# A change to a kernel

A Trainium2 kernel in Tile for eight cores. Each change is traced through the code before it is run; then its result is given, and at the end why.

## The inputs

From the reference program:

~~~python
kernel_name = 'mk_perceiver_d1_seqx_r4_036f2e'
~~~

The reference program's inputs, by name, type and shape, before any split over the cores:

~~~text
x: bfloat16 [1, 128, 512]
ctx_2048: bfloat16 [1, 12544, 512]
mask_BxSxS2_ff0: bfloat16 [1, 128, 12544]
L0_xattn_wq: bfloat16 [512, 512]
L0_xattn_bq: bfloat16 [512]
L0_xattn_wk: bfloat16 [512, 512]
L0_xattn_bk: bfloat16 [512]
L0_xattn_wv: bfloat16 [512, 512]
L0_xattn_bv: bfloat16 [512]
L0_xattn_wo: bfloat16 [512, 512]
L0_xattn_bo: bfloat16 [512]
L0_attn_Wq: bfloat16 [512, 256]
L0_attn_Wk: bfloat16 [512, 256]
L0_attn_Wkg1: bfloat16 [512, 16]
L0_attn_Wkg2: bfloat16 [16, 256]
L0_attn_bkg2: bfloat16 [256]
L0_attn_Wv: bfloat16 [512, 512]
L0_attn_Wg: bfloat16 [512, 512]
L0_attn_bg: bfloat16 [512]
L0_attn_Wo: bfloat16 [512, 512]
L0_ffn_gate_w: bfloat16 [16, 512]
L0_ffn_wg: bfloat16 [16, 512, 256]
L0_ffn_wu: bfloat16 [16, 512, 256]
L0_ffn_wd: bfloat16 [16, 256, 512]
~~~

## The kernel

This version passes the check below. Parts that the changes do not touch are left out, as marked.

~~~python
from contextlib import ExitStack
import concourse.bass as bass
import concourse.tile as tile
from concourse import mybir
F32 = mybir.dt.float32
BF16 = mybir.dt.bfloat16
ALU = mybir.AluOpType
ACTF = mybir.ActivationFunctionType
AX = mybir.AxisListType
ENG = mybir.EngineType
MAGIC = 12582912.0
SHIFT = 50.0
NK = 1568
NT = 13
KT = [(i * 128, 128) for i in range(12)] + [(1536, 32)]
LEAD = 4
GROUPS = [list(range(8))]
A8 = ("core_a", "core_b", "hbm")
SET_EXPLN = "natural_log_exp_and_others"
SET_TANH = "exp_and_others"
def input_shard_spec():
    return {
# ... lines 23 to 36 left out
def kernel(tc: tile.TileContext, ins: dict, outs: list) -> None:
    nc = tc.nc
    V, S, P, G = nc.vector, nc.scalar, nc.tensor, nc.gpsimd
    SY = nc.sync
    out = outs[0]
    pid = nc.partition_id()
    with ExitStack() as es:
# ... lines 44 to 51 left out
        def ct(shape, dt, name):
            if name not in made:
                made[name] = const.tile(shape, dt, name=name)
            return made[name]
        rot = {"i": 0, "wide": True}
        def ps(shape, dt):
            if rot["wide"]:
                rot["i"] += 1
                k = rot["i"] % 8
                if k < 4:
                    return s_pool.tile(shape, dt, name="pt", tag=f"s{k}")
                if k < 6:
                    return o_pool.tile(shape, dt, name="pt", tag=f"o{k - 4}")
            return wk_ps.tile(shape, dt, name="pt", tag="w")
        x_bf = ct([128, 512], BF16, "x_bf")
        wn = {nm: ct([128, 4, 512], BF16, nm + "_n") for nm in ("wq", "wo")}
# ... lines 68 to 74 left out
        def load_w(eng, nm):
            eng.dma_start(wn[nm][:], ins["L0_xattn_" + nm].rearrange("(a p) c -> p a c", p=128))
        def load_ctxT(a, b):
            t = ct([128, 4, b - a], BF16, f"ctxT{a}")
            SY.dma_start_transpose(t[:], ctx[a:b, :])
            cparts.append((a, b, t))
        def cT(k0, n):
            for a, b, t in cparts:
                if a <= k0 < b:
                    return t[:, :, k0 - a : k0 - a + n]
# ... lines 85 to 123 left out
        ewd = ct([128, 2, 2, 512], BF16, "ewd")
# ... lines 125 to 130 left out
        G.affine_select(out=ident[:], in_=ident[:], compare_op=ALU.is_equal, fill=0.0, base=0, pattern=[[-1, 128]], channel_multiplier=1)
# ... lines 132 to 139 left out
        G.affine_select(out=triu[:], in_=triu[:], compare_op=ALU.is_ge, fill=0.0, base=0, pattern=[[1, 128]], channel_multiplier=-1)
        sel32 = ct([128, 32], BF16, "sel32")
# ... lines 142 to 155 left out
        G.affine_select(out=mask4[:], in_=mask4[:], compare_op=ALU.is_ge, fill=0.0, base=0, pattern=[[-32, 4]], channel_multiplier=1)
        G.affine_select(out=mask4[:], in_=mask4[:], compare_op=ALU.is_ge, fill=0.0, base=31, pattern=[[32, 4]], channel_multiplier=-1)
        G.tensor_tensor(qsel[:], a16[:, 0:16].unsqueeze(1).to_broadcast([128, 4, 16]), mask4[:].unsqueeze(2).to_broadcast([128, 4, 16]), ALU.mult)
        G.tensor_copy(amat[:].rearrange("p (b t) -> p b t", t=16), a16[:, 0:16].unsqueeze(1).to_broadcast([128, 8, 16]))
        def ln_stats(src, n):
            st = tmp.tile([n, 6], F32, name="lnst", tag="lnst")
            V.bn_stats(st[:], src)
            mv = tmp.tile([n, 2], F32, name="lnmv", tag="lnmv")
            V.bn_aggr(mv[:], st[:])
            rs = tmp.tile([n, 1], F32, name="lnrs", tag="lnrs")
            S.activation(rs[:], mv[:, 1:2], ACTF.Ln, bias=1e-5)
            S.activation(rs[:], rs[:], ACTF.Exp, scale=-0.5)
            return mv, rs
        def absmax(dst, src):
            V.tensor_reduce(out=dst, in_=src, axis=AX.X, op=ALU.max, apply_absolute_value=True)
        def scale_inv(s, inv):
            V.tensor_scalar(s, s, 1.0 / 127.0, 1e-8, ALU.mult, ALU.max)
            V.reciprocal(inv, s)
        def quant2(dst, t, eng=None):
            (eng or V).tensor_scalar(dst, t, MAGIC, 127.0, ALU.subtract, ALU.min)
        def evac_clip(dst, src):
            V.tensor_scalar(dst, src, -127.0, None, ALU.max)
        def transpose_w(wnat, wT, kc, ev):
            pt = ps([128, 4, 128], BF16)
            for a in range(4):
                P.transpose(pt[:, a, :], wnat[:, a, kc * 128 : (kc + 1) * 128], ident[:])
            ev(wT[:, kc, :].rearrange("p (a q) -> p a q", a=4), pt[:])
        KTt = ct([128, 4, NK], BF16, "KTt")
        em = ct([128, 13, 128], BF16, "em")
        bcol = ct([128, 8], F32, "bcol")
        def stage_em(g):
            if g < 3:
                S.activation(em[:, 4 * g : 4 * g + 4, :], mkT[:, 4 * g : 4 * g + 4, :], ACTF.Exp)
            else:
                pm = ps([128, 128], BF16)
                P.transpose(pm[:], m_tail[:].rearrange("p g k -> p (g k)"), ident[:])
                S.activation(em[:, 12, :], pm[:], ACTF.Exp)
        def mm_K(t):
            k0, n = KT[t]
            pt = ps([128, 4, 128], F32)
            for g in range(4):
                for kc in range(4):
                    P.matmul(pt[:, g, :n], wT["wk"][:, kc, g * 128 : (g + 1) * 128], cT(k0, n)[:, kc, :], start=(kc == 0), stop=(kc == 3))
            return pt
        def ev_K(t, pt, eng=None):
            k0, n = KT[t]
            if eng is S:
                for g in range(4):
                    S.activation(KTt[:, g, k0 : k0 + n], pt[:, g, :n], ACTF.Identity, bias=bcol[:, 4 + g : 5 + g])
                return
            V.tensor_tensor(KTt[:, :, k0 : k0 + n], pt[:, :, :n], bcol[:, 4:8].unsqueeze(2).to_broadcast([128, 4, n]), ALU.add)
        def mm_V(t):
            k0, n = KT[t]
            pt = ps([128, 16, 32], F32)
            P.matmul(pt[:n].rearrange("p h d -> p (h d)"), ones_r[:, :n], bvo[:, 0, :], start=True, stop=False)
            for kc in range(4):
                P.matmul(pt[:n].rearrange("p h d -> p (h d)"), cT(k0, n)[:, kc, :], wT["wv"][:, kc, :], start=False, stop=(kc == 3))
            return pt
        def ev_V(t, pt, eng=None):
            k0, n = KT[t]
            if eng is S:
                S.copy(Vt[:n, t, :, 0:32], pt[:n])
            else:
                V.tensor_tensor(Vt[:n, t, :, 0:32], pt[:n], bv_b[:n].rearrange("p (h d) -> p h d", d=32), ALU.add)
        mbad = ct([128, 4], F32, "mbad")
        msum = ct([128, 4], F32, "msum")
        mmax = ct([128, 512], BF16, "mmax")
        mcl = ct([128, 512], BF16, "mcl")
        def mask_gap(c):
            src, n = (mkT[:, 4 * c : 4 * c + 4, :].rearrange("p a q -> p (a q)"), 512) if c < 3 else (m_tail[:, 0, :], 32)
            V.tensor_scalar(mcl[:, :n], src, -40.0, -250.0, ALU.min, ALU.max)
            S.activation(mcl[:, :n], mcl[:, :n], ACTF.Square, bias=145.0, accum_out=msum[:, c : c + 1])
        def mask_max():
            mv3 = mkT[:].rearrange("p (c a) q -> p c (a q)", c=3)
            V.tensor_tensor(mmax[:], mv3[:, 0], mv3[:, 1], ALU.max)
            V.tensor_tensor(mmax[:], mmax[:], mv3[:, 2], ALU.max)
            V.tensor_tensor(mmax[:, :32], mmax[:, :32], m_tail[:, 0, :], ALU.max)
            V.tensor_reduce(out=mbad[:, 0:1], in_=mmax[:], axis=AX.X, op=ALU.max)
        pt = ps([128, 128], F32)
        for _ in range(44):
            P.matmul(pt[:], ident[:], ident[:], start=True, stop=True)
        sw_o = ct([128, 4], F32, "sw_o")
        iw_o = ct([128, 4], F32, "iw_o")
        wot = ct([128, 4, 512], F32, "wot")
        woz = ct([128, 4, 512], BF16, "woz")
        sw_q = ct([128, 4], F32, "sw_q")
        iw_q = ct([128, 4], F32, "iw_q")
# ... lines 243 to 248 left out
        sx = ct([128, 1], F32, "sx")
        ix = ct([128, 1], F32, "ix")
        def wq_scale(a):
            S.activation(wqt[:, a, :], wn["wq"][:, a, :], ACTF.Copy, scale=iw_q[:, a : a + 1], bias=MAGIC)
        pK0 = mm_K(0)
        pt = ps([128, 8], BF16)
        P.transpose(pt[:], brow[:], ident[:8, :8])
        mv, rs = ln_stats(x_bf[:], 128)
        V.tensor_scalar(xn[:], x_bf[:], mv[:, 0:1], rs[:], ALU.subtract, ALU.mult)
        V.tensor_copy(bcol[:], pt[:])
        absmax(sx[:], xn[:])
        scale_inv(sx[:], ix[:])
        ev_K(0, pK0, S)
        V.tensor_scalar(xn[:], xn[:], ix[:], MAGIC, ALU.mult, ALU.add)
        quant2(xq[:], xn[:])
        for a in range(2):
            absmax(sw_q[:, a : a + 1], wn["wq"][:, a, :])
        scale_inv(sw_q[:, 0:2], iw_q[:, 0:2])
        ev_K(1, mm_K(1), S)
        ev_K(2, mm_K(2), S)
        wq_scale(0)
        wq_scale(1)
        for a in range(2, 4):
            absmax(sw_q[:, a : a + 1], wn["wq"][:, a, :])
        scale_inv(sw_q[:, 2:4], iw_q[:, 2:4])
        G.tensor_scalar(wqt[:, 2, :], wn["wq"][:, 2, :], iw_q[:, 2:3], MAGIC, ALU.mult, ALU.add)
        V.tensor_scalar(wqt[:, 3, :], wn["wq"][:, 3, :], iw_q[:, 3:4], MAGIC, ALU.mult, ALU.add)
        for a in (0, 1, 3, 2):
            quant2(wqz[:, a, :], wqt[:, a, :])
        pK3 = mm_K(3)
        pt = ps([128, 4, 128], BF16)
        for a in range(4):
            P.transpose(pt[:, a, :], xq[:, a * 128 : (a + 1) * 128], ident[:])
        evac_clip(xqT[:], pt[:])
        pt = ps([128, 128], F32)
        P.matmul(pt[:], sx[:].to_broadcast([128, 128]), identf[:], start=True, stop=True)
        V.tensor_copy(sxb[:], pt[:])
        ev_K(3, pK3, S)
        ev_V(0, mm_V(0), S)
        ev_V(1, mm_V(1), S)
        ev_V(2, mm_V(2), S)
        for kc in range(4):
            transpose_w(wqz, wT["wq"], kc, evac_clip)
        stage_em(0)
        stage_em(1)
        pV3 = mm_V(3)
        for a in range(2):
            absmax(sw_o[:, a : a + 1], wn["wo"][:, a, :])
        ev_V(3, pV3, S)
        stage_em(2)
        pq = ps([128, 4, 128], F32)
        for g in range(4):
            for kc in range(4):
                P.matmul(pq[:, g, :], wT["wq"][:, kc, g * 128 : (g + 1) * 128], xqT[:, kc, :], start=(kc == 0), stop=(kc == 3))
        qf = ct([128, 4, 128], F32, "qf")
        QT = ct([128, 4, 128], BF16, "QT")
        for g in range(4):
            V.scalar_tensor_tensor(qf[:, g, :], pq[:, g, :], sw_q[:, g : g + 1], sxb[:], ALU.mult, ALU.mult)
            S.activation(QT[:, g, :], qf[:, g, :], ACTF.Identity, bias=bcol[:, g : g + 1])
        stage_em(3)
        pK4 = mm_K(4)
        ev_K(4, pK4)
        rot["wide"] = False
        scale = float(1.0 / (32.0 ** 0.5))
        o_ps = [o_pool.tile([128, 264], F32, name=f"o_ps{i}", tag=f"o{i}") for i in range(2)]
        prs = [ct([128, 4, 4, 128], BF16, f"pr{i}") for i in range(2)]
        VB = ct([128, 4, 4, 33], BF16, "VB")
        G.tensor_copy(VB[:, :, :, 32], mask4[:].unsqueeze(1).to_broadcast([128, 4, 4]))
        def stage_PV(t):
            k0, n = KT[t]
            pr = prs[t % 2]
            for j in range(4):
                for g in range(4):
                    h = 4 * g + j
                    P.matmul(
                        o_ps[h // 8][:, (h % 8) * 33 : (h % 8) * 33 + 33],
                        pr[:, j, g, :],
                        Vt[:, t, h, :],
                        start=(t == 0 and j == 0 and g % 2 == 0),
                        stop=False,
                        skip_group_check=True,
                    )
        def tail_PV():
            for j in range(4):
                for b in range(2):
                    P.matmul(
                        o_ps[b][:].rearrange("p (g j d) -> p g j d", g=2, j=4)[:, :, j, :],
                        prT[:, j, :],
                        VB[:, j, 2 * b : 2 * b + 2, :],
                        start=False,
                        stop=(j == 3),
                        skip_group_check=True,
                    )
        def wo_inv(a):
            scale_inv(sw_o[:, a : a + 2], iw_o[:, a : a + 2])
        def wo_q1(a):
            G.tensor_scalar(wot[:, a, :], wn["wo"][:, a, :], iw_o[:, a : a + 1], MAGIC, ALU.mult, ALU.add)
        def wo_q2(a):
            quant2(woz[:, a, :], wot[:, a, :], G)
        def wo_q3(a):
            V.tensor_scalar(woz[:, a, :], woz[:, a, :], -127.0, None, ALU.max)
            SY.dma_start_transpose(wT["wo"][:, :, a * 128 : (a + 1) * 128], woz[:, a, :])
        prT = ct([128, 4, 128], BF16, "prT")
        swoq = ct([128, 128], F32, "swoq")
        xbq = ct([128, 128], F32, "xbq")
        def fill_xb():
            pt = ps([128, 128], F32)
            for g in range(4):
                q = slice(32 * g, 32 * g + 32)
                P.matmul(pt[q, :], ones_r[:, 0:32], bvo[:, 1, g * 128 : (g + 1) * 128], start=True, stop=False, tile_position=(0, 32 * g))
                P.matmul(pt[q, :], selp[:], x_bf[:, g * 128 : (g + 1) * 128], start=False, stop=True, tile_position=(0, 32 * g))
            S.copy(xbq[:], pt[:])
        gateT = ct([128, 4, 16], BF16, "gateT")
        wkg = ct([128, 4, 32], BF16, "wkg")
        wkg1T = ct([16, 512], BF16, "wkg1T")
        def fill_misc1():
            pt = ps([128, 128], F32)
            for g in range(4):
                P.matmul(pt[32 * g : 32 * g + 32, :], sw_o[:, g : g + 1].to_broadcast([128, 32]), identf[:], start=True, stop=True, tile_position=(0, 32 * g))
            S.copy(swoq[:], pt[:])
        def fill_misc2():
            pt = ps([128, 4, 16], BF16)
            for a in range(4):
                P.transpose(pt[:, a, :], gate_n[:, a * 128 : (a + 1) * 128], ident[:16, :16])
            S.copy(gateT[:], pt[:])
        def fill_misc4():
            pt = ps([16, 4, 128], BF16)
            for a in range(4):
                P.transpose(pt[:, a, :], wkg1[:, a, :], ident[:])
            S.copy(wkg1T[:], pt[:].rearrange("p a c -> p (a c)"))
        def fill_misc3():
            pt = ps([128, 4, 32], F32)
            for a in range(4):
                P.matmul(pt[:, a, :], wkg1T[:, a * 128 : (a + 1) * 128], wkg2[:], start=True, stop=True)
            S.copy(wkg[:], pt[:])
        bkc = ct([32, 1], F32, "bkc")
        bgc = ct([64, 1], F32, "bgc")
        onesc = ct([128, 1], F32, "onesc")
        G.memset(onesc[:], 1.0)
        ones64 = ct([64, 1], F32, "ones64")
        G.memset(ones64[:], 1.0)
        mvv = ct([128, 4], F32, "mvv")
        def fill_small1():
            G.tensor_copy(bkc[:], bkg2[:])
            G.tensor_copy(bgc[:], bg_c[:])
            V.tensor_reduce(out=mvv[:], in_=gvg[:, :, 0, :], axis=AX.X, op=ALU.add)
            G.tensor_scalar(mvv[:], mvv[:], 1.0 / 64, None, ALU.mult)
        def fill_small2():
            G.tensor_tensor(gvg[:, :, 0, :], gvg[:, :, 0, :], mvv[:].unsqueeze(2).to_broadcast([128, 4, 64]), ALU.subtract)
        wo_inv(0)
        wo_q1(0)
        wo_q2(0)
        wo_q1(1)
        fillers = {
            0: lambda: (absmax(sw_o[:, 2:3], wn["wo"][:, 2, :]), wo_q2(1)),
            1: lambda: (absmax(sw_o[:, 3:4], wn["wo"][:, 3, :]), wo_inv(2), wo_q1(2)),
            2: lambda: (wo_q3(0), wo_q3(1), wo_q2(2)),
            3: lambda: wo_q1(3),
            4: lambda: wo_q2(3),
            5: lambda: (wo_q3(2), wo_q3(3)),
            7: fill_small1,
            8: fill_small2,
        }
        pieces = []
        def add_tile(u):
            k0, n = KT[u]
            box = {}
            def piece_K(g):
                if g == 0:
                    box["K"] = ps([128, 4, 128], F32)
                for kc in range(4):
                    P.matmul(box["K"][:, g, :n], wT["wk"][:, kc, g * 128 : (g + 1) * 128], cT(k0, n)[:, kc, :], start=(kc == 0), stop=(kc == 3))
                if g == 3:
                    return lambda: ev_K(u, box["K"])
            def piece_V(kc):
                if kc == 0:
                    box["V"] = ps([128, 16, 32], F32)
                P.matmul(box["V"][:n].rearrange("p h d -> p (h d)"), cT(k0, n)[:, kc, :], wT["wv"][:, kc, :], start=(kc == 0), stop=(kc == 3))
                if kc == 3:
                    ev_V(u, box["V"])
            def piece_VB():
                pv = ps([128, 4, 32], F32)
                for g in range(4):
                    P.matmul(pv[32 * g : 32 * g + 32].rearrange("p j d -> p (j d)"), ones_r[:, 0:32], bvo[:, 0, g * 128 : (g + 1) * 128], start=True, stop=False, tile_position=(0, 32 * g), skip_group_check=True)
                for kc in range(4):
                    for g in range(4):
                        P.matmul(pv[32 * g : 32 * g + 32].rearrange("p j d -> p (j d)"), cT(k0, n)[:, kc, :], wT["wv"][:, kc, g * 128 : (g + 1) * 128], start=False, stop=(kc == 3), tile_position=(0, 32 * g), skip_group_check=True)
                V.tensor_tensor(VB[:, :, :, 0:32], pv[:].unsqueeze(2).to_broadcast([128, 4, 4, 32]), mask4[:].unsqueeze(1).unsqueeze(3).to_broadcast([128, 4, 4, 32]), ALU.mult)
            pieces.extend([lambda g=g: piece_K(g) for g in range(4)])
            if u == NT - 1:
                pieces.append(piece_VB)
            else:
                pieces.extend([lambda k=k: piece_V(k) for k in range(4)])
        for u in range(LEAD, NT):
            add_tile(u)
        flat = pieces[4:]
        n_loop = NT - 1
        total = len(flat)
        for t in range(n_loop):
            k0, n = KT[t]
            pr = prs[t % 2]
            sps = [s_pool.tile([128, 4, 128], F32, name="pt", tag=f"s{j}") for j in range(4)]
            for g in range(4):
                for j in range(4):
                    P.matmul(sps[j][:, g, :], KTt[32 * j : 32 * j + 32, g, k0 : k0 + n], QT[32 * j : 32 * j + 32, g, :], start=True, stop=True)
            def ex(j):
                S.activation(pr[:, j], sps[j][:], ACTF.Exp, bias=-SHIFT, scale=scale)
            def mul(j):
                (G if j == 0 else V).tensor_tensor(pr[:, j], pr[:, j], em[:, t, :].unsqueeze(1).to_broadcast([n, 4, 128]), ALU.mult)
            cnt = (total * (t + 1)) // n_loop - (total * t) // n_loop
            done = {"i": 0}
            def run(upto):
                while done["i"] < cnt * upto // 4 and flat:
                    f = flat.pop(0)()
                    done["i"] += 1
                    if f:
                        f()
            ex(0)
            run(1)
# ... lines 468 to 479 left out
            if t in fillers:
                fillers[t]()
        k0, n = KT[NT - 1]
        sps = [s_pool.tile([128, 128], F32, name="pt", tag=f"s{j}") for j in range(4)]
        for g in range(4):
            for j in range(4):
                P.matmul(sps[j][32 * g : 32 * g + 32, :], KTt[32 * j : 32 * j + 32, g, k0 : k0 + n], QT[32 * j : 32 * j + 32, g, :], start=True, stop=True, tile_position=(32 * j, 32 * g), skip_group_check=True)
        for j in range(4):
            S.activation(prT[:, j, :], sps[j][:], ACTF.Exp, bias=-SHIFT, scale=scale)
        for b in range(2):
            V.tensor_tensor(prT[:, 2 * b : 2 * b + 2], prT[:, 2 * b : 2 * b + 2], em[:, 12, :].unsqueeze(1).to_broadcast([128, 2, 128]), ALU.mult)
        wtile = wk_ps.tile([128, 128], F32, name="pt", tag="w")
        def warm(n):
            for _ in range(n):
                P.matmul(wtile[:], ident[:], ident[:], start=True, stop=True, skip_group_check=True)
        stage_PV(NT - 2)
        warm(6)
        tail_PV()
        o_sb = ct([128, 528], BF16, "o_sb")
        S.activation(o_sb[:, 0:264], o_ps[0][:], ACTF.Copy, bias=1e-30)
        V.tensor_scalar(o_sb[:, 264:528], o_ps[1][:], 1e-30, None, ALU.add)
        ats.close()
        tps = es.enter_context(tc.psum_pool(name="tps", bufs=6))
        def ps(shape, dt):
            return tps.tile(shape, dt, name="pt", tag="t")
        def a2a(dst, src):
            with tc.collective(replica_groups=GROUPS, shared_outs=[dst[:]], sems=1) as cc:
                inc = cc.remote_dma_broadcast_einops(dst[:], src[:], remote_sem=cc.sems[0], rearrange="R (S t) f -> S (R t) f", sizes={"S": 8})
                cc.wait_inc(cc.sems[0], inc, acquire=[dst[:]])
        def gather(dst, src):
            with tc.collective(replica_groups=GROUPS, shared_outs=[dst[:]], sems=1) as cc:
                inc = cc.remote_dma_broadcast_einops(dst[:], src[:], remote_sem=cc.sems[0], repeat="R p f -> S p R f")
                cc.wait_inc(cc.sems[0], inc, acquire=[dst[:]])
        def quad_sum(rx, n):
            pt = ps([128, n], F32)
            for g in range(4):
                P.matmul(pt[32 * g : 32 * g + 32, :], sel32[:], rx[:, g * n : (g + 1) * n], start=True, stop=True, tile_position=(0, 32 * g))
            return pt
        def tail(safe):
            o_rx = ct([128, 528], BF16, "o_rx")
            a2a(o_rx, o_sb)
            if safe is None:
                for c in range(4):
                    mask_gap(c)
                warm(12)
            po = quad_sum(o_rx, 132)
            if safe is None:
                fill_xb()
                fill_misc1()
            warm(8)
            po = po[:].rearrange("p (h d) -> p h d", d=33)
            rl = ct([128, 4], F32, "rl")
            oo = ct([128, 128], F32, "oo")
            V.reciprocal(rl[:], po[:, :, 32])
            V.tensor_tensor(oo[:].rearrange("p (h d) -> p h d", d=32), po[:, :, 0:32], rl[:].unsqueeze(2).to_broadcast([128, 4, 32]), ALU.mult)
            so = ct([128, 1], F32, "so")
            io = ct([128, 1], F32, "io")
            so4 = ct([128, 4], F32, "so4")
            absmax(so[:], oo[:])
            V.tensor_scalar(so4[:], mask4[:], so[:], None, ALU.mult)
            pt = ps([128, 4], F32)
            P.matmul(pt[:], amat[:], so4[:], start=True, stop=True)
            if safe is None:
                fill_misc2()
                fill_misc4()
            else:
                warm(8)
            V.tensor_reduce(out=so[:], in_=pt[:], axis=AX.X, op=ALU.max)
            scale_inv(so[:], io[:])
            V.tensor_scalar(oo[:], oo[:], io[:], MAGIC, ALU.mult, ALU.add)
            oq = ct([128, 128], BF16, "oq")
            quant2(oq[:], oo[:])
            warm(8)
            oqT = ct([128, 128], BF16, "oqT")
            pt = ps([128, 128], BF16)
            P.transpose(pt[:], oq[:], ident[:])
            evac_clip(oqT[:], pt[:])
            if safe is None:
                fill_misc3()
            else:
                warm(4)
            pt = ps([128, 128], F32)
            for kc in range(4):
                for g in range(4):
                    P.matmul(pt[32 * g : 32 * g + 32, :], oqT[:, 32 * kc : 32 * kc + 32], wT["wo"][:, kc, g * 128 : (g + 1) * 128], start=(kc == 0), stop=(kc == 3), tile_position=(0, 32 * g), skip_group_check=True)
            x1 = ct([128, 128], F32, "x1")
            V.scalar_tensor_tensor(x1[:], pt[:], so[:], swoq[:], ALU.mult, ALU.mult)
            V.tensor_tensor(x1[:], x1[:], xbq[:], ALU.add)
            def ln_gather(src, nm):
                st = ct([128, 6], F32, nm + "st")
                V.bn_stats(st[:], src[:])
                st4 = ct([128, 4, 6], F32, nm + "st4")
                V.tensor_tensor(st4[:], mask4[:].unsqueeze(2).to_broadcast([128, 4, 6]), st[:].unsqueeze(1).to_broadcast([128, 4, 6]), ALU.mult)
                warm(8)
                pt = ps([128, 24], F32)
                P.matmul(pt[:], amat[:], st4[:].rearrange("p g s -> p (g s)"), start=True, stop=True)
                mv = ct([128, 2], F32, nm + "mv")
                V.bn_aggr(mv[:], pt[:])
                rs = ct([128, 1], F32, nm + "rs")
                S.activation(rs[:], mv[:, 1:2], ACTF.Ln, bias=1e-5)
                S.activation(rs[:], rs[:], ACTF.Exp, scale=-0.5)
                nrm = ct([128, 128], BF16, nm + "n")
                warm(14)
                V.tensor_scalar(nrm[:], src[:], mv[:, 0:1], rs[:], ALU.subtract, ALU.mult)
                pt = ps([128, 4, 32], BF16)
                P.transpose(pt[:].rearrange("p g u -> p (g u)"), nrm[:], ident[:])
                if nm == "n2":
                    S.preload_act_table_set(SET_TANH)
                w = 66 if nm == "n2" else 64
                snd = ct([128, w], BF16, nm + "s")
                if nm == "n2" and safe is None:
                    G.tensor_copy(snd[:, 64:66], fl[:].to_broadcast([128, 2]))
                V.tensor_copy(snd[:, 0:64].rearrange("p (g t) -> p g t", t=16), pt[:, :, 0:16])
                warm(18)
                rcv = ct([128, 8, w], BF16, nm + "r")
                gather(rcv, snd)
# ... lines 596 to 637 left out
            en = ct([32, 128], F32, "en")
            S.activation(en[:], gkc[:], ACTF.Exp, scale=-1.0 / 16)
            V.tensor_scalar(sg[:], sg[:], 3e38, None, ALU.min)
            S.activation(ep[:], gkc[:], ACTF.Exp, scale=1.0 / 16)
            qd = ct([32, 128], BF16, "qd")
            kd = ct([32, 128], BF16, "kd")
            V.scalar_tensor_tensor(kd[:], pqk[:, 1, :], 0.125, en[:], ALU.mult, ALU.mult)
            S.activation(sg[:], sg[:], ACTF.Ln, bias=1.0)
            V.tensor_tensor(qd[:], pqk[:, 0, :], ep[:], ALU.mult)
            S.activation(sg[:], sg[:], ACTF.Exp, scale=-1.0)
            vT = ct([64, 128], BF16, "vT")
            V.tensor_copy(vT[:], pv[:])
            warm(16)
            pt = ps([128, 64], BF16)
            P.transpose(pt[:], vT[:], ident[:64, :64])
            vv = ct([128, 64], BF16, "vv")
            S.copy(vv[:], pt[:])
            warm(2)
            pa = ps([128, 128], F32)
            P.matmul(pa[:], kd[:], qd[:], start=True, stop=True)
            AT = ct([128, 128], BF16, "AT")
            V.tensor_tensor(sg[:], sg[:], gg[:], ALU.mult)
            V.tensor_tensor(AT[:], pa[:], triu[:], ALU.mult)
            warm(5)
            pot = ps([64, 128], F32)
            P.matmul(pot[:], vv[:], AT[:], start=True, stop=True)
# ... lines 664 to 667 left out
            sq = ct([64, 128], F32, "sq")
            va = ct([128, 1], F32, "va")
            S.activation(sq[:], pot2[:], ACTF.Square)
            warm(4)
            px = [ps([128, 256], F32) for _ in range(2)]
            pvar = ps([128, 1], F32)
            P.matmul(pvar[:], sq[:], ones64[:], start=True, stop=True)
            for i in range(2):
                P.matmul(px[i][:], ogT[:], gwo[:, i * 256 : (i + 1) * 256], start=True, stop=True)
            S.activation(va[:], pvar[:], ACTF.Ln, bias=1e-5, scale=1.0 / 64)
            S.activation(va[:], va[:], ACTF.Exp, scale=-0.5)
            g_sb = ct([128, 512], BF16, "g_sb")
            S.activation(g_sb[:, 0:256], px[0][:], ACTF.Copy, scale=va[:])
            V.tensor_scalar(g_sb[:, 256:512], px[1][:], va[:], None, ALU.mult)
            g_rx = ct([128, 512], BF16, "g_rx")
            a2a(g_rx, g_sb)
            warm(18)
            pt = quad_sum(g_rx, 128)
            x2 = ct([128, 128], F32, "x2")
            V.tensor_tensor(x2[:], pt[:], x1[:], ALU.add)
            mT = ln_gather(x2, "n2")
            pgu = [[ps([128, 2, 128], F32) for _ in range(2)] for _ in range(2)]
            def mm_gu(e):
                for i, wt in enumerate((ewg, ewu)):
                    for hf in range(2):
                        for kc in range(4):
                            P.matmul(pgu[e][i][:, hf, :], wt[:, e, kc, hf * 128 : (hf + 1) * 128], mT[:, kc], start=(kc == 0), stop=(kc == 3))
            plg = ps([16, 128], F32)
            for kc in range(4):
                P.matmul(plg[:], gateT[:, kc, :], mT[:, kc], start=(kc == 0), stop=(kc == 3))
            lgT = ct([16, 128], F32, "lgT")
            S.copy(lgT[:], plg[:])
            mm_gu(0)
            lg = wk_ps.tile([128, 16], F32, name="pt", tag="w")
            P.transpose(lg[:], lgT[:], identf[:16, :16])
            mm_gu(1)
            th = ct([128, 2, 2, 128], F32, "th")
            aT = ct([128, 2, 2, 128], BF16, "aT")
            m8 = ct([128, 8], F32, "m8")
            nm1 = ct([128, 1], F32, "nm1")
            exg = ct([128, 16], F32, "exg")
            e12 = ct([128, 2], F32, "e12")
            zs = ct([128, 1], F32, "zs")
            den = ct([128, 1], F32, "den")
            cw = ct([128, 16], F32, "cw")
            cw2 = ct([128, 2], F32, "cw2")
            S.activation(th[:, 0], pgu[0][0][:], ACTF.Tanh, scale=0.5)
            V.max(m8[:], lg[:])
            V.tensor_scalar(nm1[:], m8[:, 0:1], -1.0, None, ALU.mult)
            V.scalar_tensor_tensor(th[:, 0], th[:, 0], 1.0, pgu[0][0][:], ALU.add, ALU.mult)
            S.activation(exg[:], lg[:], ACTF.Exp, bias=nm1[:], accum_out=zs[:])
            S.activation(e12[:], m8[:, 0:2], ACTF.Exp, bias=nm1[:], accum_out=den[:])
            V.scalar_tensor_tensor(aT[:, 0], th[:, 0], 0.5, pgu[0][1][:], ALU.mult, ALU.mult)
            py = [ps([128, 512], F32) for _ in range(2)]
            V.scalar_tensor_tensor(den[:], zs[:], 1e-20, den[:], ALU.mult, ALU.add)
            V.scalar_tensor_tensor(cw[:], lg[:], m8[:, 1:2], exg[:], ALU.is_ge, ALU.mult)
            V.reciprocal(den[:], den[:])
            for hf in range(2):
                P.matmul(py[0][:], aT[:, 0, hf, :], ewd[:, 0, hf, :], start=(hf == 0), stop=(hf == 1))
            S.activation(th[:, 1], pgu[1][0][:], ACTF.Tanh, scale=0.5)
            V.tensor_scalar(cw2[:], cw[:, bass.ds(pid * 2, 2)], den[:], None, ALU.mult)
            V.scalar_tensor_tensor(th[:, 1], th[:, 1], 1.0, pgu[1][0][:], ALU.add, ALU.mult)
            V.scalar_tensor_tensor(aT[:, 1], th[:, 1], 0.5, pgu[1][1][:], ALU.mult, ALU.mult)
            warm(3)
            for hf in range(2):
                P.matmul(py[1][:], aT[:, 1, hf, :], ewd[:, 1, hf, :], start=(hf == 0), stop=(hf == 1))
            y0 = ct([128, 512], F32, "y0")
            S.activation(y0[:], py[0][:], ACTF.Copy, scale=cw2[:, 0:1])
            y_sb = ct([128, 512], BF16, "y_sb")
            V.scalar_tensor_tensor(y_sb[:], py[1][:], cw2[:, 1:2], y0[:], ALU.mult, ALU.add)
            y_rx = ct([128, 512], BF16, "y_rx")
            pr = [ps([16, 256], F32) for _ in range(2)]
            for g in range(4):
                P.matmul(pr[g // 2][:, (g % 2) * 128 : (g % 2) * 128 + 128], qsel[:, g, :], x2[:], start=(g % 2 == 0), stop=False, skip_group_check=True)
            warm(8)
            a2a(y_rx, y_sb)
            fli = None
            if safe is None:
                fl1 = ct([128, 1], F32, "fl1")
                V.tensor_reduce(out=fl1[:], in_=made["n2r"][:, :, 64], axis=AX.X, op=ALU.max)
                pf = ps([1, 1], F32)
                P.matmul(pf[:], fl1[:], onesc[:], start=True, stop=True)
                fli = ct([1, 1], mybir.dt.int32, "fli")
                V.tensor_scalar(fli[:], pf[:], 1.0, None, ALU.min)
            for i in range(2):
                P.matmul(pr[i][:], sel32[:, 0:16], y_rx[:, i * 256 : (i + 1) * 256], start=False, stop=True, skip_group_check=True)
            r16 = ct([16, 512], BF16, "r16")
            S.copy(r16[:, 0:256], pr[0][:])
            V.tensor_copy(r16[:, 256:512], pr[1][:])
            res = ct([128, 512], BF16, "res")
            with tc.collective(replica_groups=GROUPS, shared_outs=[res[:]], sems=1) as cc:
                inc = cc.remote_dma_broadcast_einops(res[:], r16[:], remote_sem=cc.sems[0], repeat="R t f -> S (R t) f")
                cc.wait_inc(cc.sems[0], inc, acquire=[res[:]])
            SY.dma_start(out[0], res[:])
            return fli
        fli = tail(None)
        flag = nc.values_load(fli[0:1, 0:1], min_val=0, max_val=1)
        with tc.If(flag > 0):
            mask_n = ct([128, NK], BF16, "mask_n")
            SY.dma_start(mask_n[:], mask[:, :])
# ... lines 768 to 772 left out
            def score(h, k0, n):
                g, j = h // 4, h % 4
                pt = ps([128, 512], F32)
                P.matmul(pt[:, :n], QT[32 * j : 32 * j + 32, g, :], KTt[32 * j : 32 * j + 32, g, k0 : k0 + n], start=True, stop=True)
                V.scalar_tensor_tensor(sc[:, :n], pt[:, :n], scale, mask_n[:, k0 : k0 + n], ALU.mult, ALU.add)
            for h in range(16):
                for i, (k0, n) in enumerate(spans):
                    score(h, k0, n)
                    V.tensor_reduce(out=cm[:, h, i : i + 1], in_=sc[:, :n], axis=AX.X, op=ALU.max)
            mx = ct([128, 16], F32, "mx")
            V.tensor_reduce(out=mx[:], in_=cm[:], axis=AX.X, op=ALU.max)
            mxr = ct([128, 8, 16], F32, "mxr")
            gather(mxr, mx)
            V.tensor_reduce(out=mx[:], in_=mxr[:].rearrange("p r h -> p h r"), axis=AX.X, op=ALU.max)
            for h in range(16):
                po = ps([128, 33], F32)
# ... lines 789 to 805 left out
~~~

## The check

Each version is built for the chip and then run in the instruction-level simulator with its race detector on. The run must end, and the outputs must be finite and agree with the reference within bounds. A version can fail by a data race, a semaphore race, a deadlock, NaN or inf, wrong values, a read of memory that it has not written, or a refusal by the build. The simulator fills memory that was never written with NaN and refuses most reads of bytes that still belong to an earlier tile. Tile gives a tile its slot at its first write; tiles of one tag take their slots in the order in which the code first writes them, while other ready work may be reordered; a deadlock over slots is found when the kernel is built.

## Change 1, to the kernel above

~~~diff
--- before.py
+++ after.py
@@ -220,11 +220,11 @@
         mbad = ct([128, 4], F32, "mbad")
         msum = ct([128, 4], F32, "msum")
         mmax = ct([128, 512], BF16, "mmax")
-        mcl = ct([128, 512], BF16, "mcl")
+        mcl = ct([128, 4, 512], BF16, "mcl")
         def mask_gap(c):
             src, n = (mkT[:, 4 * c : 4 * c + 4, :].rearrange("p a q -> p (a q)"), 512) if c < 3 else (m_tail[:, 0, :], 32)
-            V.tensor_scalar(mcl[:, :n], src, -40.0, -250.0, ALU.min, ALU.max)
-            S.activation(mcl[:, :n], mcl[:, :n], ACTF.Square, bias=145.0, accum_out=msum[:, c : c + 1])
+            V.tensor_scalar(mcl[:, c, :n], src, -40.0, -250.0, ALU.min, ALU.max)
+            S.activation(mcl[:, c, :n], mcl[:, c, :n], ACTF.Square, bias=145.0, accum_out=msum[:, c : c + 1])
         def mask_max():
             mv3 = mkT[:].rearrange("p (c a) q -> p c (a q)", c=3)
             V.tensor_tensor(mmax[:], mv3[:, 0], mv3[:, 1], ALU.max)
@@ -255,7 +255,7 @@
         P.transpose(pt[:], brow[:], ident[:8, :8])
         mv, rs = ln_stats(x_bf[:], 128)
         V.tensor_scalar(xn[:], x_bf[:], mv[:, 0:1], rs[:], ALU.subtract, ALU.mult)
-        V.tensor_copy(bcol[:], pt[:])
+        S.copy(bcol[:], pt[:])
         absmax(sx[:], xn[:])
         scale_inv(sx[:], ix[:])
         ev_K(0, pK0, S)
@@ -286,28 +286,25 @@
         ev_K(3, pK3, S)
         ev_V(0, mm_V(0), S)
         ev_V(1, mm_V(1), S)
-        ev_V(2, mm_V(2), S)
         for kc in range(4):
             transpose_w(wqz, wT["wq"], kc, evac_clip)
-        stage_em(0)
-        stage_em(1)
-        pV3 = mm_V(3)
+        ev_V(2, mm_V(2), S)
         for a in range(2):
             absmax(sw_o[:, a : a + 1], wn["wo"][:, a, :])
-        ev_V(3, pV3, S)
-        stage_em(2)
+        stage_em(0)
         pq = ps([128, 4, 128], F32)
         for g in range(4):
             for kc in range(4):
                 P.matmul(pq[:, g, :], wT["wq"][:, kc, g * 128 : (g + 1) * 128], xqT[:, kc, :], start=(kc == 0), stop=(kc == 3))
+        pV3 = mm_V(3)
         qf = ct([128, 4, 128], F32, "qf")
         QT = ct([128, 4, 128], BF16, "QT")
         for g in range(4):
             V.scalar_tensor_tensor(qf[:, g, :], pq[:, g, :], sw_q[:, g : g + 1], sxb[:], ALU.mult, ALU.mult)
             S.activation(QT[:, g, :], qf[:, g, :], ACTF.Identity, bias=bcol[:, g : g + 1])
-        stage_em(3)
-        pK4 = mm_K(4)
-        ev_K(4, pK4)
+        ev_V(3, pV3, S)
+        for c in range(1, 4):
+            stage_em(c)
         rot["wide"] = False
         scale = float(1.0 / (32.0 ** 0.5))
         o_ps = [o_pool.tile([128, 264], F32, name=f"o_ps{i}", tag=f"o{i}") for i in range(2)]
@@ -344,7 +341,7 @@
         def wo_q1(a):
             G.tensor_scalar(wot[:, a, :], wn["wo"][:, a, :], iw_o[:, a : a + 1], MAGIC, ALU.mult, ALU.add)
         def wo_q2(a):
-            quant2(woz[:, a, :], wot[:, a, :], G)
+            quant2(woz[:, a, :], wot[:, a, :])
         def wo_q3(a):
             V.tensor_scalar(woz[:, a, :], woz[:, a, :], -127.0, None, ALU.max)
             SY.dma_start_transpose(wT["wo"][:, :, a * 128 : (a + 1) * 128], woz[:, a, :])
@@ -386,7 +383,7 @@
         onesc = ct([128, 1], F32, "onesc")
         G.memset(onesc[:], 1.0)
         ones64 = ct([64, 1], F32, "ones64")
-        G.memset(ones64[:], 1.0)
+        G.memset(ones64[:], 1.0 / 64)
         mvv = ct([128, 4], F32, "mvv")
         def fill_small1():
             G.tensor_copy(bkc[:], bkg2[:])
@@ -397,15 +394,15 @@
             G.tensor_tensor(gvg[:, :, 0, :], gvg[:, :, 0, :], mvv[:].unsqueeze(2).to_broadcast([128, 4, 64]), ALU.subtract)
         wo_inv(0)
         wo_q1(0)
-        wo_q2(0)
         wo_q1(1)
         fillers = {
-            0: lambda: (absmax(sw_o[:, 2:3], wn["wo"][:, 2, :]), wo_q2(1)),
-            1: lambda: (absmax(sw_o[:, 3:4], wn["wo"][:, 3, :]), wo_inv(2), wo_q1(2)),
-            2: lambda: (wo_q3(0), wo_q3(1), wo_q2(2)),
-            3: lambda: wo_q1(3),
-            4: lambda: wo_q2(3),
-            5: lambda: (wo_q3(2), wo_q3(3)),
+            0: lambda: absmax(sw_o[:, 2:3], wn["wo"][:, 2, :]),
+            1: lambda: (wo_q2(0), wo_q3(0)),
+            2: lambda: absmax(sw_o[:, 3:4], wn["wo"][:, 3, :]),
+            3: lambda: (wo_inv(2), wo_q1(2), wo_q2(1), wo_q3(1)),
+            4: lambda: (wo_q1(3), wo_q2(2)),
+            5: lambda: (wo_q3(2), wo_q2(3)),
+            6: lambda: wo_q3(3),
             7: fill_small1,
             8: fill_small2,
         }
@@ -439,9 +436,9 @@
                 pieces.append(piece_VB)
             else:
                 pieces.extend([lambda k=k: piece_V(k) for k in range(4)])
-        for u in range(LEAD, NT):
+        for u in [4, 5, 6, 7, 8, 9, 12, 10, 11]:
             add_tile(u)
-        flat = pieces[4:]
+        flat = pieces
         n_loop = NT - 1
         total = len(flat)
         for t in range(n_loop):
@@ -455,7 +452,7 @@
                 S.activation(pr[:, j], sps[j][:], ACTF.Exp, bias=-SHIFT, scale=scale)
             def mul(j):
                 (G if j == 0 else V).tensor_tensor(pr[:, j], pr[:, j], em[:, t, :].unsqueeze(1).to_broadcast([n, 4, 128]), ALU.mult)
-            cnt = (total * (t + 1)) // n_loop - (total * t) // n_loop
+            cnt = 8 if t == 0 else ((total - 8) * (2 * t)) // 22 - ((total - 8) * (2 * t - 2)) // 22
             done = {"i": 0}
             def run(upto):
                 while done["i"] < cnt * upto // 4 and flat:
@@ -493,7 +490,6 @@
             for _ in range(n):
                 P.matmul(wtile[:], ident[:], ident[:], start=True, stop=True, skip_group_check=True)
         stage_PV(NT - 2)
-        warm(6)
         tail_PV()
         o_sb = ct([128, 528], BF16, "o_sb")
         S.activation(o_sb[:, 0:264], o_ps[0][:], ACTF.Copy, bias=1e-30)
@@ -521,7 +517,7 @@
             if safe is None:
                 for c in range(4):
                     mask_gap(c)
-                warm(12)
+                warm(26)
             po = quad_sum(o_rx, 132)
             if safe is None:
                 fill_xb()
@@ -542,14 +538,12 @@
             if safe is None:
                 fill_misc2()
                 fill_misc4()
-            else:
-                warm(8)
+            warm(8)
             V.tensor_reduce(out=so[:], in_=pt[:], axis=AX.X, op=ALU.max)
             scale_inv(so[:], io[:])
             V.tensor_scalar(oo[:], oo[:], io[:], MAGIC, ALU.mult, ALU.add)
             oq = ct([128, 128], BF16, "oq")
             quant2(oq[:], oo[:])
-            warm(8)
             oqT = ct([128, 128], BF16, "oqT")
             pt = ps([128, 128], BF16)
             P.transpose(pt[:], oq[:], ident[:])
@@ -674,7 +668,7 @@
             P.matmul(pvar[:], sq[:], ones64[:], start=True, stop=True)
             for i in range(2):
                 P.matmul(px[i][:], ogT[:], gwo[:, i * 256 : (i + 1) * 256], start=True, stop=True)
-            S.activation(va[:], pvar[:], ACTF.Ln, bias=1e-5, scale=1.0 / 64)
+            S.activation(va[:], pvar[:], ACTF.Ln, bias=1e-5)
             S.activation(va[:], va[:], ACTF.Exp, scale=-0.5)
             g_sb = ct([128, 512], BF16, "g_sb")
             S.activation(g_sb[:, 0:256], px[0][:], ACTF.Copy, scale=va[:])
@@ -718,29 +712,34 @@
             S.activation(exg[:], lg[:], ACTF.Exp, bias=nm1[:], accum_out=zs[:])
             S.activation(e12[:], m8[:, 0:2], ACTF.Exp, bias=nm1[:], accum_out=den[:])
             V.scalar_tensor_tensor(aT[:, 0], th[:, 0], 0.5, pgu[0][1][:], ALU.mult, ALU.mult)
-            py = [ps([128, 512], F32) for _ in range(2)]
+            py0 = ps([128, 512], F32)
+            py1 = [ps([128, 256], F32) for _ in range(2)]
             V.scalar_tensor_tensor(den[:], zs[:], 1e-20, den[:], ALU.mult, ALU.add)
+            for hf in range(2):
+                P.matmul(py0[:], aT[:, 0, hf, :], ewd[:, 0, hf, :], start=(hf == 0), stop=(hf == 1))
+            S.activation(th[:, 1], pgu[1][0][:], ACTF.Tanh, scale=0.5)
+            V.scalar_tensor_tensor(th[:, 1], th[:, 1], 1.0, pgu[1][0][:], ALU.add, ALU.mult)
+            V.reciprocal(den[:], den[:])
+            V.scalar_tensor_tensor(aT[:, 1], th[:, 1], 0.5, pgu[1][1][:], ALU.mult, ALU.mult)
             V.scalar_tensor_tensor(cw[:], lg[:], m8[:, 1:2], exg[:], ALU.is_ge, ALU.mult)
-            V.reciprocal(den[:], den[:])
-            for hf in range(2):
-                P.matmul(py[0][:], aT[:, 0, hf, :], ewd[:, 0, hf, :], start=(hf == 0), stop=(hf == 1))
-            S.activation(th[:, 1], pgu[1][0][:], ACTF.Tanh, scale=0.5)
             V.tensor_scalar(cw2[:], cw[:, bass.ds(pid * 2, 2)], den[:], None, ALU.mult)
-            V.scalar_tensor_tensor(th[:, 1], th[:, 1], 1.0, pgu[1][0][:], ALU.add, ALU.mult)
-            V.scalar_tensor_tensor(aT[:, 1], th[:, 1], 0.5, pgu[1][1][:], ALU.mult, ALU.mult)
+            y_sb = [ct([128, 512], BF16, f"y_sb{e}") for e in range(2)]
             warm(3)
-            for hf in range(2):
-                P.matmul(py[1][:], aT[:, 1, hf, :], ewd[:, 1, hf, :], start=(hf == 0), stop=(hf == 1))
-            y0 = ct([128, 512], F32, "y0")
-            S.activation(y0[:], py[0][:], ACTF.Copy, scale=cw2[:, 0:1])
-            y_sb = ct([128, 512], BF16, "y_sb")
-            V.scalar_tensor_tensor(y_sb[:], py[1][:], cw2[:, 1:2], y0[:], ALU.mult, ALU.add)
-            y_rx = ct([128, 512], BF16, "y_rx")
+            for i in range(2):
+                for hf in range(2):
+                    P.matmul(py1[i][:], aT[:, 1, hf, :], ewd[:, 1, hf, i * 256 : (i + 1) * 256], start=(hf == 0), stop=(hf == 1))
+            S.activation(y_sb[0][:], py0[:], ACTF.Copy, scale=cw2[:, 0:1])
+            V.tensor_scalar(y_sb[1][:, 0:256], py1[0][:], cw2[:, 1:2], None, ALU.mult)
+            S.activation(y_sb[1][:, 256:512], py1[1][:], ACTF.Copy, scale=cw2[:, 1:2])
+            y_rx = [ct([128, 512], BF16, f"y_rx{e}") for e in range(2)]
             pr = [ps([16, 256], F32) for _ in range(2)]
             for g in range(4):
                 P.matmul(pr[g // 2][:, (g % 2) * 128 : (g % 2) * 128 + 128], qsel[:, g, :], x2[:], start=(g % 2 == 0), stop=False, skip_group_check=True)
             warm(8)
-            a2a(y_rx, y_sb)
+            with tc.collective(replica_groups=GROUPS, shared_outs=[y[:] for y in y_rx], sems=2) as cc:
+                incs = [cc.remote_dma_broadcast_einops(y_rx[e][:], y_sb[e][:], remote_sem=cc.sems[e], rearrange="R (S t) f -> S (R t) f", sizes={"S": 8}) for e in range(2)]
+                for e in range(2):
+                    cc.wait_inc(cc.sems[e], incs[e], acquire=[y_rx[e][:]])
             fli = None
             if safe is None:
                 fl1 = ct([128, 1], F32, "fl1")
@@ -749,8 +748,9 @@
                 P.matmul(pf[:], fl1[:], onesc[:], start=True, stop=True)
                 fli = ct([1, 1], mybir.dt.int32, "fli")
                 V.tensor_scalar(fli[:], pf[:], 1.0, None, ALU.min)
-            for i in range(2):
-                P.matmul(pr[i][:], sel32[:, 0:16], y_rx[:, i * 256 : (i + 1) * 256], start=False, stop=True, skip_group_check=True)
+            for e in range(2):
+                for i in range(2):
+                    P.matmul(pr[i][:], sel32[:, 0:16], y_rx[e][:, i * 256 : (i + 1) * 256], start=False, stop=(e == 1), skip_group_check=True)
             r16 = ct([16, 512], BF16, "r16")
             S.copy(r16[:, 0:256], pr[0][:])
             V.tensor_copy(r16[:, 256:512], pr[1][:])
~~~

### Trace

1. The hunks in order.
 - `mcl` becomes `[128, 4, 512]` BF16, and `mask_gap(c)` uses plane `c`.
 - `bcol` is copied out of PSUM by `S.copy`.
 - The prologue is reordered: `ev_V(2)`, `stage_em`, `pV3`. The up-front `pK4 = mm_K(4)` with its `ev_K(4, pK4)` is removed.
 - `wo_q2` runs on V instead of G.
 - `ones64` becomes 1/64, and the `scale=1.0 / 64` of the Ln goes.
 - `fillers` is respread over trips 0 to 6.
 - The tile order becomes `[4, 5, 6, 7, 8, 9, 12, 10, 11]`, `flat = pieces`, and `cnt` has a new formula.
 - Several `warm` counts change.
 - `py` becomes `py0` plus two `py1` halves, with two `y_sb` and two `y_rx`. One collective now has two sends on `sems=2`, and the last matmul sum runs over `e`.

2. `mcl`. Can `mask_gap(3)` read unwritten columns? `n` is 32, V writes `mcl[:, 3, :32]`, and S reads the same slice. `msum[:, 3:4]` is still written by the accumulator. Growth is 3 KiB per partition. `y0` (2 KiB) goes, and one extra `y_sb` and one extra `y_rx` add 2 KiB, so the net is about +3 KiB. No total can be formed from the printed lines.

3. `S.copy(bcol[:], pt[:])`. ScalarE may read any dtype from PSUM, as the Trainium skill's PSUM page says, and the destination is SBUF. `ev_K(0, pK0, S)` reads `bcol[:, 4 + g : 5 + g]` later in program order, so Tile orders the pair.

4. Prologue. Does any consumer precede its producer? `pq` reads `wT["wq"]` and `xqT`; both are written earlier by `evac_clip`. `pV3` is filled after `pq` and evacuated by `ev_V(3, pV3, S)` after the four QT steps. Those steps depend on `pq`, not on `pV3`, so there is no cycle over slots. `stage_em(0)` to `stage_em(3)` all still occur before the loop, so `em` is complete. The removed lines wrote `KTt` columns 512 to 639; some piece must now write them before trip 4.

5. `wo` fillers, per index.
 - 0: `wo_q1(0)` before the loop; q2 and q3 at t=1.
 - 1: q1 before the loop; q2 and q3 at t=3.
 - 2: absmax at t=0, then `wo_inv(2)` and q1 at t=3, q2 at t=4, q3 at t=5.
 - 3: absmax at t=2 (before `wo_inv(2)` reads `sw_o[:, 2:4]`), q1 at t=4, q2 at t=5, q3 at t=6.
 The order holds. `quant2` on V is a two-op `tensor_scalar` from SBUF F32 to SBUF BF16, a form V already runs.

6. `ones64`. `pvar` becomes the mean of squares instead of the sum, and the Ln drops the factor 1/64. The two cancel, and 1/64 is exact in F32. Any use of `ones64` in left-out lines cannot be judged.

7. Piece counts. `add_tile(u)` gives 4 K pieces plus 4 V pieces, or 4 plus `piece_VB` for u = 12. Eight ordinary tiles give 64 and tile 12 gives 5, so `total` is 69. Cumulative ends in the new order: tile 4 at 8, 5 at 16, 6 at 24, 7 at 32, 8 at 40, 9 at 48, 12 at 53, 10 at 61, 11 at 69. A tile's `ev_K` runs when its fourth K piece returns the lambda: tile 4 at 4, 9 at 44, 12 at 52, 10 at 57, 11 at 65.

8. Quota per trip. `cnt` is 8 at t=0, then differences of `61 * 2t // 22`. These cumulative values are 5, 11, 16, 22, 27, 33, 38, 44, 49, 55, 61 for t = 1 to 11. With the first 8, the pieces issued after each trip 0 to 11 are 8, 13, 19, 24, 30, 35, 41, 46, 52, 57, 63, 69. The sum equals `total`, so nothing is left over.

9. Is every K tile written before its trip? Trip `t` begins with `P.matmul(sps[j][:, g, :], KTt[32 * j : 32 * j + 32, g, k0 : k0 + n], ...)`, which reads tile `t` before `run(1)`.
 - Trip 4: 24 issued, 4 needed.
 - Trip 5: 30 against 12.
 - Trip 9: 52 against 44.
 - Trip 10: 57 against 57, met exactly.
 - Trip 11: 63 against 65, not met.

10. Trip 11 by piece. Pieces 62 and 63 are `piece_K(0)` and `piece_K(1)` of tile 11. `piece_K(2)` and `piece_K(3)` are pieces 64 and 65, issued inside trip 11. `ev_K(11, box["K"])` is returned only for `g == 3` and writes all four groups at once. So `KTt[:, :, 1408:1536]` holds nothing when the first score matmul of trip 11 is traced. Tile follows traced order: it sees a read and then a later write, and makes the write wait, so it cannot move the evacuation ahead of the score.

11. Does another line write those columns? `ev_K` is the only printed writer of `KTt`. The prologue calls it for tiles 0 to 3, and pieces for 4 to 12. Tile 12 writes 1536 to 1567 only. Could `run` pop more than `cnt`? It is bounded by `cnt * upto // 4`, so `run(4)` gives `cnt`. The calls after `run(1)` lie in left-out lines; with quotas that sum to 69 the printed design points to a last `upto` of 4. In the earlier version 65 pieces with `65 * 11 // 12 = 59` stood against tile 11's need of 56, so its order had slack. Moving tile 12's five pieces ahead of tile 11 uses that up.

12. V side. `stage_PV(10)` needs piece 61; 63 are issued after trip 10. `Vt` tile 11 needs 69, reached by the loop's end, before the printed `stage_PV(NT - 2)`. `VB` is complete at piece 53, and tile 12's K at 52. These close.

13. Expert tail. The `tps` pool has 6 buffers. `pgu` takes 4, `plg` 1, `py0` 1. `py1` is first written after `aT[:, 1]`, when both `pgu[0]` tiles have been read. The two `pr` tiles follow after `plg` and the `pgu[1]` readers, so no slot cycle appears. `py1[i]` are separate tiles and thus separate banks.

14. Two sends. Each `y_rx[e]` has its own semaphore `cc.sems[e]` and its own wait with `acquire`. The final sum is `start=False` for both `e`, with `stop=(e == 1)`. The bank's start came from the `qsel` matmuls, whose columns cover all 256, so the adds land on written bits. The sum equals the earlier expression apart from BF16 rounding of each part.

15. Weighing. The hunks outside the schedule close. The finding of steps 9 to 11 holds on every schedule: trip 11's score matmuls read 128 columns of `KTt` never written. The simulator holds NaN there, so NaN would be the consequence in `sps` and later `o_ps`; the cause and the first event is the unwritten read. The remaining doubt is the left-out `run` calls. Forecast: failure by a read of memory never written.

Verdict before the run: it reads memory that it has not written, or goes out of bounds (chance of passing: 9 in 100).

### Result

The version read memory that it had not written, or went out of bounds.

~~~text
concourse.bass_interp.WorkerFailure: Worker process crashed during simulation: 1 (exit code 1), 2 (exit code 1), 3 (exit code 1), 4 (exit code 1), 5 (exit code 1), 6 (exit code 1), 7 (exit code 1), 8 (exit code 1)
Worker 1 raised RuntimeError: Attempt to read data for sbuf tensor KTt_210 (id: 45) accessed memory that's uninitialized
(The other workers' errors are in this exception's `raised`, and on stderr.)
~~~

## Trying a fix

Steps 9 and 10 found it: the message's `KTt` is likely the tile 11 columns, with 63 pieces issued and 65 needed. The order list set it off. Tile 11 needs its K pieces before trip 11; tile 12 is read only after the loop, so it can go last.

~~~diff
--- before.py
+++ after.py
@@ -437,5 +437,5 @@
             else:
                 pieces.extend([lambda k=k: piece_V(k) for k in range(4)])
-        for u in [4, 5, 6, 7, 8, 9, 12, 10, 11]:
+        for u in range(LEAD, NT):
             add_tile(u)
         flat = pieces
~~~

Tile 10's K pieces now end at 52, with 57 issued before trip 10. Tile 11's end at 60, with 63 issued before trip 11. Tile 11's V ends at 64 and `piece_VB` at 69, both before their printed readers after the loop. The piece total and SBUF use stay the same. The left-out `run` calls and the numerics of the expert tail, which the early stop may have hidden, are the remaining risk. Chance of passing: 88 in 100.

The patched version passed the check.

The message names `KTt` but not the columns; the pass, with only the order list changed, bears out that under this `cnt`, with each tile's pieces queued whole by `add_tile`, tile 11's K pieces have to come before tile 12's; the patched version was not run on a chip. The patch cures the fault and adds no ordering. It gives up only the early place of tile 12; `flat = pieces` and the new `cnt` stay. Another place to mend is `cnt`, which would have to issue two more pieces before trip 11. The other hunks passed only together, so none is proven alone.

## Why change 1 failed

The rule is Tile's: it orders a read and a write of the same bytes of one tile as they were traced, so a write traced after the read cannot feed it. Before the change, tile 11's K ended at piece 56 with 59 issued, which protected its scores. A chip would be harmed too: trip 11's scores would use whatever lay in those columns, not tile 11's keys (not run).

The trace in hindsight. Step 9 decided it, with step 10 on which piece returns `ev_K`; both hold. Recounted, the issue totals of step 8, the exact meeting at trip 10 in step 9 and the slack of the earlier kernel in step 11 hold as well. Steps 11 and 15 rested on left-out `run` calls. A smaller last `upto` would issue fewer pieces, so the finding would stand; a last `upto` of 5 or more would have issued piece 65 before trip 11, and the refused read speaks against that. The first result settles that the unwritten read is refused before any NaN is computed. The build, which finds a deadlock over slots, had already let this version through to the simulation, and that bears out the steps on the slots. That result does not test the values of the expert tail or the two sends; the patched version keeps those lines, and its pass supports them in the simulator only.

To carry over. When pieces of work queued for a loop are reordered or their per-trip quota is changed, tabulate the cumulative count issued before each trip against the index of the piece that evacuates that trip's input, down to the last trip.
